# Pooled embedding lookup, chunk-parallel LSTM with seam check, two-layer output head

A Trainium2 kernel in raw Bass, and a series of changes to it. Each change is traced through the code, then its result is given.

Indices are pooled by one-hot histogram matmuls against an embedding table split into three bf16 parts, block by block over 32 blocks of 16 units. The LSTM sequence is cut into 32 chunks that step together: a warm-up run is interleaved with the histogram blocks, a main run follows, and a vote on the chunk seams decides whether runs are repeated. The tensor engine fills PSUM banks for counts, pooled rows, transposes and gates; the scalar and vector engines evacuate them and compute the cell, while GpSimd forms remainders, sums row parts and keeps hidden states. Sync moves indices, weights and input terms by DMA, through DRAM between the warm-up and the later runs. Counting semaphores alone order the engines; `bias` shares its bytes with `wih_sb`, and `bias3` holds the three bias parts.

## The inputs

The reference program's inputs, by name, type and shape:

~~~text
r_diag_idx: int32 [2048, 32, 8]
r_proc_idx: int32 [2048, 32, 8]
L0_rec_embedding: float32 [12500, 128]
L0_rec_W_ih: float32 [2048, 256]
L0_rec_W_hh: float32 [2048, 512]
L0_rec_b_ih: float32 [2048]
L0_rec_b_hh: float32 [2048]
L0_rec_W1: float32 [256, 512]
L0_rec_b1: float32 [256]
L0_rec_W_out: float32 [100, 256]
L0_rec_b_out: float32 [100]
~~~

## The kernel

This version passes the check below.

~~~python
from contextlib import ExitStack
import concourse.bass as bass
from concourse import mybir
ALU = mybir.AluOpType
ACT = mybir.ActivationFunctionType
AX = mybir.AxisListType
F32 = mybir.dt.float32
BF16 = mybir.dt.bfloat16
I32 = mybir.dt.int32
I16 = mybir.dt.int16
P = 128
T = 2048
V, D = 12500, 128
POOLED = 256
MEAN_OVER = 8
HALVES = POOLED // P
ROWS = 2 * T
LO = 128
HI = -(-V // LO)
BLOCK = 128
BLOCKS = ROWS // BLOCK
UNIT = 8
UNITS = BLOCK // UNIT
CODE = LO + HI
TCHUNKS = 7
THI = HI // TCHUNKS
STAGED = 4
GXBUFS = 4
H = 512
G4 = 4 * H
KH = H // P
NJ = H // P
CH = 32
L = T // CH
WARM = 52
TOL = 2.0 ** -19
H2 = 256
C = 100
FIRST = L - WARM
WARM_BLOCKS = WARM // 2
HALF = UNITS // 2
FIRST_STEPS = 3
WARM_END = FIRST_STEPS + WARM_BLOCKS
SPLIT_AT = [[7 * (k // 2) + at[k % 2] for k in range(TCHUNKS)] for at in ((-2, 0), (1, 4), (6, 9))]
BIAS_AT = [28, 31, 32, 35]
GIF, OUTG = (0, 0, 384), (1, 384, 128)
def lstm_kernel(nc, raw_idx, table, w_ih, w_hh, b_ih, b_hh, w1, b1, w_out, b_out, out):
    ctx = ExitStack()
    with ctx:
        def sb(name, shape, dt):
            return ctx.enter_context(nc.sbuf_tensor(name, shape, dt))
        def sem(name):
            return ctx.enter_context(nc.semaphore(name))
        tparts = sb("tparts", [P, 3 * HI * D], BF16)
        counts = sb("counts", [P, 2 * HI * BLOCK], BF16)
        codes = sb("codes", [P, 2 * UNIT * HALVES * CODE], BF16)
        whh = sb("whh", [P, KH * G4], F32)
        wih_sb = sb("wih", [P, 2 * G4], F32)
        bias3 = sb("bias3", [P, G4], BF16)
        raw = sb("raw", [P, 2, BLOCK * HALVES], I32)
        lo2 = sb("lo2", [P, BLOCK * HALVES, 2], I16)
        hi2 = sb("hi2", [P, BLOCK * HALVES, 2], I16)
        ramp = sb("ramp", [P, LO], I16)
        ramp32 = counts[:, 0:2 * LO].bitcast(I32)
        ident = sb("ident", [P, P], F32)
        shift = sb("shift", [P, P], F32)
        biassel = sb("biassel", [P, CH], BF16)
        ones = sb("ones", [P, P], F32)
        xparts = sb("xparts", [P, 2, 3 * D], F32)
        xT_new = sb("xT_new", [P, 2, BLOCK], F32)
        gx_new = sb("gx_new", [P, 2, 4 * P], F32)
        tparts_v = tparts[:, :].rearrange("p (h n d) -> p h n d", n=3, d=D)
        def parts(hi):
            return tparts[:, hi * 3 * D:(hi + 1) * 3 * D]
        def tpart(n, k):
            return tparts_v[:, k * THI:(k + 1) * THI, n, :]
        def cnt(buf):
            return counts[:, buf * HI * BLOCK:(buf + 1) * HI * BLOCK].rearrange("p (h r) -> p h r", r=BLOCK)
        UC = UNIT * HALVES
        def lo_codes(buf):
            at = buf * UC * CODE
            return codes[:, at:at + UC * LO].rearrange("p (c v) -> p c v", v=LO)
        def hi_codes(buf):
            at = buf * UC * CODE + UC * LO
            return codes[:, at:at + UC * HI].rearrange("p (c v) -> p c v", v=HI)
        SW = THI * D
        first_stage = counts[:, HI * BLOCK:HI * BLOCK + 2 * (TCHUNKS - STAGED) * SW].bitcast(F32)
        def stage(k):
            if k < TCHUNKS - STAGED:
                return first_stage[:, k * SW:(k + 1) * SW]
            k -= TCHUNKS - STAGED
            return whh[:, k * SW:(k + 1) * SW]
        def stage_v(k):
            return stage(k).rearrange("p (h d) -> p h d", d=D)
        bias = wih_sb[:, 0:G4]
        wih = wih_sb[:, :].rearrange("p (k n) -> p k n", k=2)
        hs = counts[:, 0:2 * KH * T].bitcast(F32).rearrange("p (k c l) -> p k c l", k=KH, c=CH)
        hs_flat = counts[:, 0:2 * KH * T].bitcast(F32).rearrange("p (k t) -> p k t", k=KH)
        rest = tparts[:, :].bitcast(F32)
        taken = [0]
        def carve(n):
            taken[0] += n
            return rest[:, taken[0] - n:taken[0]]
        def tile(name, n):
            return sb(name, [P, n], F32)[:, :]
        gc = tile("gc", 2 * P)
        sig_if = tile("sig_if", 2 * P)
        products = tile("products", 2 * P)
        tanh_g, c_now = gc[:, 0:P], gc[:, P:2 * P]
        tanh_c = products[:, 0:P]
        sig_o, h_now = (tile(name, P) for name in ("sig_o", "h_now"))
        hT = [tile(f"hT{i}", P) for i in range(2)]
        start = carve(2 * P)
        gx_old = carve(GXBUFS * 4 * P).rearrange("p (m n) -> p m n", m=GXBUFS)
        diff = carve(2 * P)
        sq = carve(2 * P)
        agree = carve(2 * P)
        agree_row = carve(1)
        redo = carve(1).bitcast(I32)
        w1_sb = carve(KH * H2).rearrange("p (k n) -> p k n", k=KH)
        wo_sb = carve(2 * C).rearrange("p (k n) -> p k n", k=2)
        b1_sb = carve(2)
        bo_sb = carve(C)
        h1 = [carve(2 * 512).rearrange("p (m n) -> p m n", m=2) for _ in range(2)]
        out_sb = carve(T // P * C).rearrange("p (n c) -> p n c", c=C)
        whh_v = whh[:, :].rearrange("p (k n) -> p k n", k=KH)
        ps = ctx.enter_context(nc.psum_tensor("ps", [P, 8, 512], F32))
        X_BANK = 4
        T_BANK = 6
        S_BANK = 7
        def xT_ps(par):
            return ps[:, T_BANK, par * BLOCK:(par + 1) * BLOCK]
        hT_ps = ps[:, T_BANK, 2 * P:3 * P]
        seam_ps = ps[:, T_BANK, 2 * P:4 * P]
        votes_ps = ps[0:1, S_BANK, 0:1]
        def early(par):
            return lambda rows, s: ps[rows, S_BANK, 0:3 * P] if s == 0 else ps[rows, X_BANK + par, 3 * P:4 * P]
        def later(par):
            return lambda rows, s: ps[rows, 2 * par + s, 0:(3 * P if s == 0 else P)]
        EVERY = slice(0, P)
        raw_in = [sem(f"raw_in{i}") for i in range(2)]
        decoded = sem("decoded")
        codes_ready = sem("codes_ready")
        counts_full = sem("counts_full")
        counts_out = sem("counts_out")
        x_full = sem("x_full")
        x_out = sem("x_out")
        x_half = sem("x_half")
        x_summed = sem("x_summed")
        xT_full = sem("xT_full")
        xT_out = sem("xT_out")
        gx_full = sem("gx_full")
        gx_out = sem("gx_out")
        gx_kept = [sem(f"gx_kept{i}") for i in range(2)]
        table_in = [sem(f"table_in{k}") for k in range(TCHUNKS)]
        tail_zero = sem("tail_zero")
        top_done, mid_done, low_done = sem("top_done"), sem("mid_done"), sem("low_done")
        rest1_done, rest2_done = sem("rest1_done"), sem("rest2_done")
        ones_set, ident_set, shift_set, biassel_set = (sem(x) for x in ("ones_set", "ident_set", "shift_set",
                                                                         "biassel_set"))
        ramp_ready = sem("ramp_ready")
        blank = sem("blank")
        whh_in, wih_in, bias_in, head_in = sem("whh_in"), sem("wih_in"), sem("bias_in"), sem("head_in")
        bias_zero = sem("bias_zero")
        biassel_zero = sem("biassel_zero")
        bias_split, bias_rest, bias3_zero = sem("bias_split"), sem("bias_rest"), sem("bias3_zero")
        warm_c_zero = sem("warm_c_zero")
        seam1 = sem("seam1")
        seam1_set = sem("seam1_set")
        seam2 = sem("seam2")
        compare = sem("compare")
        compare_step = sem("compare_step")
        agree_sum = sem("agree_sum")
        redo_set = sem("redo_set")
        restarted = sem("restarted")
        start_kept = sem("start_kept")
        h1_full = sem("h1_full")
        h1_ready = sem("h1_ready")
        y_full = sem("y_full")
        y_out = sem("y_out")
        stored = sem("stored")
        gx_dram = nc.dram_tensor("gx_dram", (L, P, 4 * P), F32, kind="Internal").ap()
        class Run:
            def __init__(self, name, keep):
                self.keep = keep
                self.x_in = [sem(f"{name}_x_in{i}") for i in range(GXBUFS)]
                self.full = [sem(f"{name}_full{s}") for s in range(2)]
                self.gates = self.full if keep else [sem(f"{name}_gates{s}") for s in range(2)]
                self.gif = sem(name + "_gif")
                self.tc = sem(name + "_tc")
                self.o = sem(name + "_o")
                self.terms = sem(name + "_terms")
                self.c = sem(name + "_c")
                self.h = sem(name + "_h")
                self.turned = sem(name + "_turned")
                self.hT = sem(name + "_hT")
                self.kept = sem(name + "_kept")
        warm = Run("warm", False)
        main = Run("main", True)
        again = Run("again", True)
        def redo_needed(eng, n):
            eng.wait_ge(redo_set, n + 1)
            return eng.If(eng.value_load(redo[0:1, 0:1], min_val=0, max_val=1) > 0)
        block = ctx.enter_context(nc.Block())
        @block.sync
        def _(sp):
            def load_raw(b, buf):
                sp.dma_start(raw[:, buf, :], raw_idx[b]).then_inc(raw_in[buf], 16)
            load_raw(0, 0)
            load_raw(1, 1)
            full = table[0:(HI - 1) * LO, :].rearrange("(h l) d -> l h d", l=LO)
            for k in range(TCHUNKS):
                if k == 1:
                    sp.wait_ge(bias_zero, 1)
                    for q in range(3):
                        sp.dma_start(bias[32 * q:32 * q + 1, :], b_ih).then_inc(bias_in, 16)
                        sp.dma_start(bias[32 * q + 1:32 * q + 2, :], b_hh).then_inc(bias_in, 16)
                if k < TCHUNKS - 1:
                    sp.dma_start(stage(k).rearrange("p (h d) -> p h d", d=D),
                                 full[:, k * THI:(k + 1) * THI, :]).then_inc(table_in[k], 16)
                else:
                    sp.dma_start(stage(k)[:, 0:(THI - 1) * D].rearrange("p (h d) -> p h d", d=D),
                                 full[:, k * THI:HI - 1, :]).then_inc(table_in[k], 16)
                    sp.wait_ge(tail_zero, 1)
                    sp.dma_start(stage(k)[0:V - (HI - 1) * LO, (THI - 1) * D:THI * D],
                                 table[(HI - 1) * LO:V, :]).then_inc(table_in[k], 16)
            def next_raw(b, buf):
                sp.wait_ge(decoded, 2 * b + 2)
                load_raw(b + 2, buf)
            def keep_gx(s, buf, step):
                sp.wait_ge(gx_out, 2 * s + 2)
                sp.dma_start(gx_dram[step], gx_new[:, buf, :]).then_inc(gx_kept[buf], 16)
            for b in range(3):
                next_raw(b, b % 2)
                if b == 1:
                    sp.wait_ge(low_done, TCHUNKS)
                    sp.dma_start(whh[:, :], w_hh).then_inc(whh_in, 16)
                    sp.wait_ge(bias_split, 4)
                    sp.dma_start(wih_sb[:, :], w_ih).then_inc(wih_in, 16)
            with sp.Fori(0, WARM_BLOCKS // 2) as i:
                for e in range(2):
                    next_raw(2 * i + e + 3, 1 - e)
                    for half in range(2):
                        s = 2 * (2 * i + e) + half
                        keep_gx(s, half, s + FIRST)
            for b in range(WARM_BLOCKS, BLOCKS):
                if b + 5 < BLOCKS:
                    next_raw(b + 3, (b + 3) % 2)
                for half in range(2):
                    keep_gx(2 * b + half, half, 2 * (b - WARM_BLOCKS) + half)
            def load_gx(r, step, m):
                sp.dma_start(gx_old[:, m, :], gx_dram[step]).then_inc(r.x_in[m], 16)
            def run(r, base):
                for m in range(GXBUFS):
                    load_gx(r, m, m)
                with sp.Fori(1, L // GXBUFS) as i:
                    for m in range(GXBUFS):
                        sp.wait_ge(r.full[1], base + GXBUFS * i + m - (GXBUFS - 1))
                        load_gx(r, GXBUFS * i + m, m)
            sp.wait_ge(x_full, BLOCKS)
            for buf in range(2):
                sp.wait_ge(gx_kept[buf], 16 * BLOCKS)
            run(main, 0)
            with redo_needed(sp, 0):
                run(again, 0)
                with redo_needed(sp, 1):
                    with sp.Fori(1, CH - 1) as n:
                        sp.wait_ge(again.full[1], n * L)
                        run(again, n * L)
                sp.nop()
            sp.wait_ge(x_full, BLOCKS)
            sp.dma_start(w1_sb, w1.rearrange("p (k n) -> p k n", k=KH)).then_inc(head_in, 16)
            sp.dma_start(wo_sb, w_out.rearrange("p (k n) -> p k n", k=2)).then_inc(head_in, 16)
            sp.dma_start(b1_sb, b1).then_inc(head_in, 16)
            sp.dma_start(bo_sb[0:1, :], b_out).then_inc(head_in, 16)
            out_v = out.rearrange("(n p) c -> p n c", p=P)
            for n in range(4):
                sp.wait_ge(y_out, 4 * n + 4)
                sp.dma_start(out_v[:, 4 * n:4 * n + 4, :], out_sb[:, 4 * n:4 * n + 4, :]).then_inc(stored, 16)
            sp.wait_ge(stored, 16 * 4)
        @block.tensor
        def _(pe):
            def histogram(b, u, first_block=False):
                lo, hi = lo_codes(u % 2), hi_codes(u % 2)
                pe.wait_ge(codes_ready, b * UNITS + u + 1)
                if not (first_block and u < 2):
                    pe.wait_ge(counts_out, b * UNITS + u - 1)
                for r in range(UNIT):
                    at = HI * (r % 4)
                    for half in range(HALVES):
                        col = r * HALVES + half
                        mm = nc.tensor.matmul(ps[:, 2 * (u % 2) + r // 4, at:at + HI], lo[:, col, :], hi[:, col, :],
                                              start=(half == 0), stop=(half == HALVES - 1))
                mm.then_inc(counts_full, 1)
            def pool_slice(b, par, u, of, table_waits=False):
                if u == 0:
                    pe.wait_ge(counts_out, b * UNITS + UNITS)
                c = cnt(par)
                for hi in range(HI * u // of, HI * (u + 1) // of):
                    if table_waits and (hi % THI == 0 or hi == HI * u // of):
                        pe.wait_ge(low_done, hi // THI + 1)
                    mm = nc.tensor.matmul(ps[:, X_BANK + par, 0:3 * D], c[:, hi, :], parts(hi),
                                          start=(hi == 0), stop=(hi == HI - 1))
                if u == of - 1:
                    mm.then_inc(x_full, 1)
            def quad(j):
                return slice(CH * j, CH * j + CH)
            def bias_part(place, seg):
                s, c0, n = seg
                for j in range(NJ):
                    nc.tensor.matmul(place(quad(j), s), biassel[:, :],
                                     bias3[:, j * 512 + c0:j * 512 + c0 + n], start=True, stop=False)
            def x_part(place, seg, x, ks=(0, 1)):
                s, c0, n = seg
                for k in ks:
                    for j in range(NJ):
                        mm = nc.tensor.matmul(place(quad(j), s), x[:, CH * k:CH * k + CH],
                                              wih[:, k, j * 512 + c0:j * 512 + c0 + n],
                                              start=False, stop=(k == 1))
                return mm
            def h_part(r, place, seg, par, ks=range(KH)):
                s, c0, n = seg
                for k in ks:
                    for j in range(NJ):
                        mm = nc.tensor.matmul(place(quad(j), s), hT[par][:, CH * k:CH * k + CH],
                                              whh_v[:, k, j * 512 + c0:j * 512 + c0 + n],
                                              start=(k == 0 and not r.keep), stop=(k == KH - 1))
                if KH - 1 in ks:
                    mm.then_inc(r.full[s], 1)
            def turn_h(r, s):
                pe.wait_ge(r.h, s + 1)
                nc.tensor.transpose(hT_ps, h_now, ident[:, :]).then_inc(r.turned, 1)
            def turn_x(b, par):
                pe.wait_ge(x_summed, b + 1)
                nc.tensor.transpose(xT_ps(par), xparts[:, par, 0:D], ident[:, :]).then_inc(xT_full, 1)
            def gx_gif(par, x, ks):
                if 0 in ks:
                    bias_part(early(par), GIF)
                mm = x_part(early(par), GIF, x, ks)
                if 1 in ks:
                    mm.then_inc(gx_full, 1)
            def gx_o(par, x):
                bias_part(early(par), OUTG)
                x_part(early(par), OUTG, x).then_inc(gx_full, 1)
            def x_of(par, half):
                return xT_new[:, par, half * 2 * CH:(half + 1) * 2 * CH]
            def beside(u, b, par, steps):
                v, half = u % HALF, u // HALF
                s, place = 2 * b + half, early(1 - par)
                if steps:
                    if v == 0:
                        pe.wait_ge(gx_out, 2 * s + 1)
                        pe.wait_ge(warm.hT, s + 1)
                        h_part(warm, place, GIF, half, (0, 1))
                    if v in (1, 2):
                        h_part(warm, place, GIF, half, (v + 1,))
                if v == 3:
                    if half == 0:
                        pe.wait_ge(x_out, b + 2)
                    elif not steps:
                        pe.wait_ge(gx_out, 2 * s)
                    gx_o(1 - par, x_of(par, half))
                if v == 4 and steps:
                    pe.wait_ge(gx_out, 2 * s + 2)
                    h_part(warm, place, OUTG, half)
                if v == 5:
                    if steps:
                        pe.wait_ge(warm.gif, s + 1)
                    else:
                        pe.wait_ge(gx_out, 2 * s + 1)
                    if half == 1:
                        pe.wait_ge(xT_out, b + 2)
                    gx_gif(1 - par, x_of(half ^ par, 1 - half), (0,))
                if v == 6:
                    gx_gif(1 - par, x_of(half ^ par, 1 - half), (1,))
            def body(b, par, table_waits=False, pool=True, turn=True, x=True, steps=True):
                for u in range(UNITS):
                    histogram(b, u, first_block=not pool)
                    if x and steps and u % HALF == HALF - 1:
                        turn_h(warm, 2 * (b - 3) + u // HALF)
                    if pool:
                        pool_slice(b - 1, 1 - par, u, UNITS, table_waits)
                    if x:
                        beside(u, b - 3, 1 - par, steps)
                    if turn and u == 2:
                        if not steps and b == WARM_END:
                            pe.wait_ge(seam1_set, 1)
                        turn_x(b - 2, par)
            body(0, 0, pool=False, turn=False, x=False)
            body(1, 1, table_waits=True, turn=False, x=False)
            body(2, 0, x=False)
            pe.wait_ge(bias_split, 4)
            pe.wait_ge(bias3_zero, 1)
            pe.wait_ge(biassel_set, 1)
            pe.wait_ge(wih_in, 16)
            pe.wait_ge(xT_out, 1)
            gx_gif(1, x_of(0, 0), (0, 1))
            pe.wait_ge(whh_in, 16)
            with pe.Fori(0, WARM_BLOCKS // 2) as i:
                for e in range(2):
                    body(2 * i + e + 3, 1 - e)
            def seam(done):
                nc.tensor.matmul(seam_ps[:, 0:P], shift[:, :], c_now, start=True, stop=True)
                nc.tensor.matmul(seam_ps[:, P:2 * P], h_now, shift[:, :], start=True, stop=True).then_inc(done, 1)
            pe.wait_ge(warm.hT, WARM + 1)
            pe.wait_ge(shift_set, 1)
            seam(seam1)
            for b in range(WARM_BLOCKS + 3, BLOCKS):
                body(b, b % 2, steps=False)
            def gx(s, seg):
                par = s // 2 % 2
                pe.wait_ge(gx_out, 2 * s - 1 if seg is GIF else 2 * s)
                if seg is GIF:
                    gx_gif(par, x_of(par, s % 2), (0, 1))
                else:
                    gx_o(1 - par, x_of(par, s % 2))
            s = 2 * (BLOCKS - 3)
            pool_slice(BLOCKS - 1, 1, 0, 2)
            turn_x(BLOCKS - 2, 0)
            pe.wait_ge(x_out, BLOCKS - 1)
            gx(s, OUTG)
            gx(s + 1, GIF)
            gx(s + 1, OUTG)
            pool_slice(BLOCKS - 1, 1, 1, 2)
            pe.wait_ge(xT_out, BLOCKS - 1)
            gx(s + 2, GIF)
            pe.wait_ge(x_out, BLOCKS)
            gx(s + 2, OUTG)
            gx(s + 3, GIF)
            turn_x(BLOCKS - 1, 1)
            gx(s + 3, OUTG)
            pe.wait_ge(xT_out, BLOCKS)
            for t in (s + 4, s + 5):
                gx(t, GIF)
                gx(t, OUTG)
            def gx_part(r, place, m, loads):
                pe.wait_ge(r.x_in[m], loads)
                for g, c0, n in (GIF, OUTG):
                    nc.tensor.matmul(place(EVERY, g), ident[:, :], gx_old[:, m, c0:c0 + n], start=True, stop=False)
            def step(r, s, q, loads):
                par = q % 2
                h_part(r, later(par), GIF, par)
                h_part(r, later(par), OUTG, par)
                if loads is not None:
                    gx_part(r, later(1 - par), (q + 1) % GXBUFS, loads)
                turn_h(r, s)
                pe.wait_ge(r.hT, s + 1)
            def run(r, base, turns, begin):
                gx_part(r, later(0), 0, turns + 16)
                begin()
                with pe.Fori(0, L // 4 - 1) as i:
                    for q in range(4):
                        step(r, base + 4 * i + q, q, turns + 16 * i + (32 if q == 3 else 16))
                for q in range(4):
                    step(r, base + L - 4 + q, q, turns + 4 * L if q < 3 else None)
            run(main, 0, 0, lambda: pe.wait_ge(seam1_set, 1))
            def vote(n):
                seam(seam2)
                pe.wait_ge(compare, n + 1)
                nc.tensor.matmul(votes_ps, agree_row, ones[:, 0:1], start=True, stop=True)\
                    .then_inc(agree_sum, 1)
            vote(0)
            pe.wait_ge(main.kept, L + 2)
            with redo_needed(pe, 0):
                pe.wait_ge(restarted, 1)
                run(again, 0, 0, lambda: None)
                vote(1)
                pe.wait_ge(again.kept, L + 2)
                with redo_needed(pe, 1):
                    with pe.Fori(1, CH - 1) as n:
                        seam(seam2)
                        pe.wait_ge(restarted, n + 1)
                        run(again, n * L, n * 4 * L, lambda: None)
                    pe.wait_ge(again.kept, (CH - 1) * L + 2)
                pe.nop()
            pe.wait_ge(head_in, 64)
            def hidden(n):
                for m in range(2):
                    q = 2 * n + m
                    if q >= 4:
                        pe.wait_ge(h1_ready, q - 3)
                    for k in range(KH):
                        mm = nc.tensor.matmul(ps[:, q % 4, :], w1_sb[:, k, m * P:(m + 1) * P],
                                              hs_flat[:, k, 512 * n:512 * n + 512],
                                              start=(k == 0), stop=(k == KH - 1))
                    mm.then_inc(h1_full, 1)
            def head(n):
                pe.wait_ge(h1_ready, 2 * n + 2)
                for t in range(4):
                    y = 4 * n + t
                    if y >= 2:
                        pe.wait_ge(y_out, y - 1)
                    o = ps[:, 4 + y % 2, 0:C]
                    nc.tensor.matmul(o, ones[0:1, :], bo_sb[0:1, :], start=True, stop=False)
                    for m in range(2):
                        mm = nc.tensor.matmul(o, h1[n % 2][:, m, P * t:P * t + P], wo_sb[:, m, :],
                                              start=False, stop=(m == 1))
                    mm.then_inc(y_full, 1)
            hidden(0)
            for n in range(4):
                if n < 3:
                    hidden(n + 1)
                head(n)
        @block.scalar
        def _(act):
            def split(part_n, k):
                if part_n == 0:
                    act.wait_ge(table_in[k], 32 if k == TCHUNKS - 1 else 16)
                else:
                    act.wait_ge((rest1_done, rest2_done)[part_n - 1], k + 1)
                nc.scalar.activation(tpart(part_n, k), stage_v(k), ACT.Copy)\
                    .then_inc((top_done, mid_done, low_done)[part_n], 1)
            def take_counts(b, par, g):
                act.wait_ge(counts_full, b * UNITS + g + 1)
                at = ps[:, 2 * (g % 2):2 * (g % 2) + 2, 0:4 * HI].rearrange("p b (r h) -> p h b r", h=HI)
                nc.scalar.activation(cnt(par)[:, :, g * UNIT:(g + 1) * UNIT].rearrange("p h (b r) -> p h b r", b=2),
                                     at, ACT.Copy).then_inc(counts_out, 1)
            def x_rows_out(b, par):
                act.wait_ge(x_full, b + 1)
                nc.scalar.activation(xparts[:, par, :], ps[:, X_BANK + par, 0:3 * D], ACT.Copy,
                                     scale=1.0 / MEAN_OVER).then_inc(x_out, 1)
            def x_turned_out(b, par):
                act.wait_ge(xT_full, b + 1)
                nc.scalar.activation(xT_new[:, par, :], xT_ps(par), ACT.Copy).then_inc(xT_out, 1)
            def gx_gif_out(s, buf, par, kept):
                if kept is not None:
                    act.wait_ge(gx_kept[buf], kept)
                act.wait_ge(gx_full, 2 * s + 1)
                nc.scalar.activation(gx_new[:, buf, 0:3 * P], early(par)(EVERY, 0), ACT.Copy).then_inc(gx_out, 1)
            def gx_o_out(s, buf, par):
                act.wait_ge(gx_full, 2 * s + 2)
                nc.scalar.activation(gx_new[:, buf, 3 * P:4 * P], early(par)(EVERY, 1), ACT.Copy).then_inc(gx_out, 1)
            def act_gif(r, s, place):
                act.wait_ge(r.gates[0], s + 1)
                nc.scalar.activation(sig_if, place(EVERY, 0)[:, P:3 * P], ACT.Sigmoid)
                nc.scalar.activation(tanh_g, place(EVERY, 0)[:, 0:P], ACT.Tanh).then_inc(r.gif, 1)
            def act_o(r, s, place):
                act.wait_ge(r.gates[1], s + 1)
                nc.scalar.activation(sig_o, place(EVERY, 1), ACT.Sigmoid).then_inc(r.o, 1)
            def act_c(r, s):
                act.wait_ge(r.c, s + 1)
                nc.scalar.activation(tanh_c, c_now, ACT.Tanh).then_inc(r.tc, 1)
            def body(b, par, turn=True, x=True, steps=True, splits=None):
                if turn:
                    x_rows_out(b - 2, par)
                for u in range(UNITS):
                    take_counts(b, par, u)
                    if splits is not None:
                        splits(b * UNITS + u)
                    if turn and u == 3:
                        x_turned_out(b - 2, par)
                    if x:
                        v, half = u % HALF, u // HALF
                        s = 2 * (b - 3) + half
                        if v == 3:
                            if steps:
                                act_gif(warm, s, early(par))
                            gx_o_out(s, half, par)
                        if steps and v == 4:
                            act_c(warm, s)
                        if steps and v == 5:
                            act_o(warm, s, early(par))
                        if v == 6:
                            first = half == 0 and b is FIRST_STEPS
                            gx_gif_out(s + 1, 1 - half, par, None if first else 16 * (b - 3 + half))
                        if v == 7:
                            if steps:
                                act.wait_ge(warm.turned, s + 1)
                                nc.scalar.activation(hT[1 - half], hT_ps, ACT.Copy).then_inc(warm.hT, 1)
            act.wait_ge(ones_set, 1)
            nc.scalar.activation(xparts[:, 0, 0:1], ones[:, 0:1], ACT.Sigmoid)
            nc.scalar.activation(hT[0], ones[:, :], ACT.Copy, scale=0.0).then_inc(warm.hT, 1)
            def split_bias(n):
                rows = (slice(0, 96), slice(32, 64), slice(64, 96), slice(64, 96))[n]
                if n == 0:
                    act.wait_ge(bias_in, 16 * 6)
                else:
                    act.wait_ge(bias_rest, 1 if n < 3 else 2)
                nc.scalar.activation(bias3[rows, :], bias[rows, :], ACT.Copy).then_inc(bias_split, 1)
            def splits(unit):
                for k in range(TCHUNKS):
                    for part_n in range(3):
                        if unit == SPLIT_AT[part_n][k]:
                            split(part_n, k)
                if unit in BIAS_AT:
                    split_bias(BIAS_AT.index(unit))
            split(0, 0)
            body(0, 0, turn=False, x=False, splits=splits)
            act.wait_ge(low_done, TCHUNKS - STAGED)
            body(1, 1, turn=False, x=False, splits=splits)
            body(2, 0, x=False, splits=splits)
            gx_gif_out(0, 0, 1, None)
            body(FIRST_STEPS, 1)
            with act.Fori(0, WARM_BLOCKS // 2 - 1) as i:
                for e in range(2):
                    body(2 * i + e + 4, e)
            body(WARM_BLOCKS + 2, 0)
            for b in range(WARM_BLOCKS + 3, BLOCKS):
                body(b, b % 2, steps=False)
            def gx_out_of(s, seg):
                if seg is GIF:
                    gx_gif_out(s, s % 2, 0, 16 * (s // 2))
                else:
                    gx_o_out(s, s % 2, 1 - s // 2 % 2)
            s = 2 * (BLOCKS - 3)
            x_rows_out(BLOCKS - 2, 0)
            x_turned_out(BLOCKS - 2, 0)
            for t, seg in ((s, OUTG), (s + 1, GIF), (s + 1, OUTG)):
                gx_out_of(t, seg)
            x_rows_out(BLOCKS - 1, 1)
            for t, seg in ((s + 2, GIF), (s + 2, OUTG), (s + 3, GIF)):
                gx_out_of(t, seg)
            x_turned_out(BLOCKS - 1, 1)
            for t, seg in ((s + 3, OUTG), (s + 4, GIF), (s + 4, OUTG), (s + 5, GIF), (s + 5, OUTG)):
                gx_out_of(t, seg)
            def run(r, base):
                with act.Fori(0, L // 2) as i:
                    for par in range(2):
                        s = base + 2 * i + par
                        act_gif(r, s, later(par))
                        act_o(r, s, later(par))
                        act_c(r, s)
            run(main, 0)
            with redo_needed(act, 0):
                run(again, 0)
                with redo_needed(act, 1):
                    with act.Fori(1, CH - 1) as n:
                        run(again, n * L)
                act.nop()
            act.wait_ge(head_in, 64)
            for n in range(4):
                if n >= 2:
                    act.wait_ge(y_full, 4 * (n - 1))
                for m in range(2):
                    q = 2 * n + m
                    act.wait_ge(h1_full, q + 1)
                    nc.scalar.activation(h1[n % 2][:, m, :], ps[:, q % 4, :], ACT.Relu,
                                         bias=b1_sb[:, m:m + 1]).then_inc(h1_ready, 1)
        @block.vector
        def _(dve):
            nc.vector.memset(biassel[:, :], 0.0).then_inc(biassel_zero, 1)
            dve.wait_ge(biassel_zero, 1)
            for q in range(3):
                last = nc.vector.memset(biassel[32 * q:32 * q + 2, :], 1.0)
            last.then_inc(biassel_set, 1)
            dve.wait_ge(ramp_ready, 1)
            nc.vector.tensor_copy(ramp[:, :], ramp32).then_inc(ramp_ready, 1)
            dve.wait_ge(ramp_ready, 2)
            def decode(b, buf):
                dve.wait_ge(raw_in[buf], 16 * b + 16)
                low16 = raw[:, buf, :].bitcast(I16).rearrange("p (c e) -> p c e", e=2)[:, :, 0:1]\
                    .to_broadcast([P, BLOCK * HALVES, 2])
                nc.vector.tensor_scalar(lo2[:, :, :], low16, LO - 1, None, ALU.bitwise_and).then_inc(decoded, 1)
                nc.vector.tensor_scalar(hi2[:, :, :], low16, 7, None, ALU.logical_shift_right).then_inc(decoded, 1)
            def one_hot(codes_v, n, pairs, u):
                c = pairs[:, UC * u:UC * u + UC, :].unsqueeze(2).to_broadcast([P, UC, n // 2, 2])
                r = ramp[:, 0:n].rearrange("p (v e) -> p v e", e=2).unsqueeze(1).to_broadcast([P, UC, n // 2, 2])
                return nc.vector.tensor_tensor(codes_v.rearrange("p c (v e) -> p c v e", e=2), c, r, ALU.is_equal)
            def add_gx(r, s, par, buf, seg):
                g, c0, n = seg
                dve.wait_ge(r.full[g], s + 1)
                at = early(par)(EVERY, g)
                nc.vector.tensor_tensor(at, at, gx_new[:, buf, c0:c0 + n], ALU.add).then_inc(r.gates[g], 1)
            def dve_c(r, s):
                dve.wait_ge(r.gif, s + 1)
                nc.vector.tensor_tensor(products, sig_if, gc, ALU.mult).then_inc(r.terms, 1)
                dve.wait_ge(r.terms, s + 1)
                nc.vector.tensor_tensor(c_now, products[:, 0:P], products[:, P:2 * P], ALU.add).then_inc(r.c, 1)
            def dve_h(r, s):
                dve.wait_ge(r.o, s + 1)
                dve.wait_ge(r.tc, s + 1)
                nc.vector.tensor_tensor(h_now, sig_o, tanh_c, ALU.mult).then_inc(r.h, 1)
            def dve_hT(r, s, par):
                if r.keep:
                    dve.wait_ge(r.kept, s + 1)
                dve.wait_ge(r.turned, s + 1)
                nc.vector.tensor_copy(hT[1 - par], hT_ps).then_inc(r.hT, 1)
            def body(b, buf, turn, steps=True, first=False):
                if not first:
                    dve.wait_ge(codes_ready, b * UNITS)
                decode(turn, buf)
                dve.wait_ge(decoded, 2 * b + 2)
                for u in range(UNITS):
                    if not (first and u < 2):
                        dve.wait_ge(counts_full, b * UNITS + u - 1)
                    one_hot(lo_codes(u % 2), LO, lo2, u)
                    one_hot(hi_codes(u % 2), HI, hi2, u).then_inc(codes_ready, 1)
                    if steps:
                        s = 2 * (b - 3) + u // HALF
                        if u % HALF == 4:
                            add_gx(warm, s, buf, u // HALF, GIF)
                        if u % HALF == 5:
                            dve_c(warm, s)
                        if u % HALF == 6:
                            add_gx(warm, s, buf, u // HALF, OUTG)
                        if u % HALF == 7:
                            dve_h(warm, s)
            nc.vector.memset(c_now, 0.0).then_inc(warm_c_zero, 1)
            nc.vector.memset(bias3[96:128, :], 0.0).then_inc(bias3_zero, 1)
            body(0, 0, 0, steps=False, first=True)
            body(1, 1, 0, steps=False)
            body(2, 0, 1, steps=False)
            dve.wait_ge(warm_c_zero, 1)
            with dve.Fori(0, WARM_BLOCKS // 2) as i:
                for e in range(2):
                    body(2 * i + e + 3, 1 - e, i + 1 + e)
            def from_seam(done):
                nc.vector.tensor_copy(c_now, seam_ps[:, 0:P])
                nc.vector.tensor_copy(hT[0], seam_ps[:, P:2 * P]).then_inc(done, 1)
            dve.wait_ge(seam1, 1)
            from_seam(seam1_set)
            for b in range(WARM_BLOCKS + 3, BLOCKS):
                body(b, b % 2, b // 2, steps=False)
            def run(r, base):
                with dve.Fori(0, L // 2) as i:
                    for par in range(2):
                        s = base + 2 * i + par
                        dve_c(r, s)
                        dve_h(r, s)
                        dve_hT(r, s, par)
            def keep_start(done, n):
                dve.wait_ge(done, n)
                nc.vector.tensor_copy(start[:, 0:P], c_now)
                nc.vector.tensor_copy(start[:, P:2 * P], hT[0]).then_inc(start_kept, 1)
                dve.wait_ge(start_kept, n)
            def vote(n):
                dve.wait_ge(seam2, n + 1)
                nc.vector.tensor_tensor(diff, seam_ps, start, ALU.subtract).then_inc(compare_step, 1)
                dve.wait_ge(compare_step, 3 * n + 1)
                nc.vector.tensor_tensor(sq, diff, diff, ALU.mult).then_inc(compare_step, 1)
                dve.wait_ge(compare_step, 3 * n + 2)
                nc.vector.tensor_scalar(agree, sq, TOL * TOL, None, ALU.is_le).then_inc(compare_step, 1)
                dve.wait_ge(compare_step, 3 * n + 3)
                nc.vector.tensor_reduce(agree_row, agree, AX.X, ALU.add).then_inc(compare, 1)
                dve.wait_ge(agree_sum, n + 1)
                nc.vector.tensor_scalar(redo[0:1, :], votes_ps, float(2 * P * P), None, ALU.is_lt)\
                    .then_inc(redo_set, 1)
            dve.wait_ge(x_full, BLOCKS)
            keep_start(seam1_set, 1)
            run(main, 0)
            vote(0)
            with redo_needed(dve, 0):
                dve.wait_ge(main.kept, L + 2)
                from_seam(restarted)
                keep_start(restarted, 1)
                run(again, 0)
                vote(1)
                with redo_needed(dve, 1):
                    with dve.Fori(1, CH - 1) as n:
                        dve.wait_ge(again.kept, n * L + 2)
                        dve.wait_ge(seam2, n + 2)
                        from_seam(restarted)
                        run(again, n * L)
                dve.nop()
            for y in range(T // P):
                dve.wait_ge(y_full, y + 1)
                nc.vector.tensor_copy(out_sb[:, y, :], ps[:, 4 + y % 2, 0:C]).then_inc(y_out, 1)
        @block.gpsimd
        def _(pool):
            nc.gpsimd.iota(ramp32, pattern=[[1, LO]], base=0, channel_multiplier=0).then_inc(ramp_ready, 1)
            nc.gpsimd.memset(bias, 0.0).then_inc(bias_zero, 1)
            nc.gpsimd.memset(stage(TCHUNKS - 1)[:, (THI - 1) * D:THI * D], 0.0).then_inc(tail_zero, 1)
            nc.gpsimd.memset(ident[:, :], 0.0).then_inc(blank, 1)
            nc.gpsimd.memset(shift[:, :], 0.0).then_inc(blank, 1)
            nc.gpsimd.memset(ones[:, :], 1.0).then_inc(ones_set, 1)
            pool.wait_ge(blank, 2)
            nc.gpsimd.affine_select(out=ident[:, :], in_=ident[:, :], compare_op=ALU.not_equal, fill=1.0,
                                    base=0, pattern=[[-1, P]], channel_multiplier=1).then_inc(ident_set, 1)
            nc.gpsimd.affine_select(out=shift[:, :], in_=shift[:, :], compare_op=ALU.not_equal, fill=1.0,
                                    base=1, pattern=[[-1, P]], channel_multiplier=1).then_inc(blank, 1)
            pool.wait_ge(blank, 3)
            nc.gpsimd.memset(shift[:, :].rearrange("p (j c) -> p j c", c=CH)[:, :, 0:1], 0.0).then_inc(shift_set, 1)
            def rest(n, k, wait, done):
                pool.wait_ge(wait, k + 1)
                nc.gpsimd.tensor_tensor(stage_v(k), stage_v(k), tpart(n, k), ALU.subtract).then_inc(done, 1)
            for step in range(TCHUNKS + 1):
                if step < TCHUNKS:
                    rest(0, step, top_done, rest1_done)
                if step >= 1:
                    rest(1, step - 1, mid_done, rest2_done)
            for part_n, rows in enumerate((slice(0, 96), slice(64, 96))):
                pool.wait_ge(bias_split, (1, 3)[part_n])
                nc.gpsimd.tensor_tensor(bias[rows, :], bias[rows, :], bias3[rows, :], ALU.subtract).then_inc(bias_rest, 1)
            def sum_parts(b, par):
                pool.wait_ge(x_out, b + 1)
                top, mid, low = (xparts[:, par, n * D:(n + 1) * D] for n in range(3))
                nc.gpsimd.tensor_tensor(mid, mid, low, ALU.add).then_inc(x_half, 1)
                pool.wait_ge(x_half, b + 1)
                nc.gpsimd.tensor_tensor(top, top, mid, ALU.add).then_inc(x_summed, 1)
            pool.wait_ge(bias_rest, 2)
            with pool.Fori(0, BLOCKS // 2) as i:
                for par in range(2):
                    sum_parts(2 * i + par, par)
            def keep(r, l, par):
                if r.keep:
                    nc.gpsimd.tensor_copy(hs[:, :, :, bass.ds(l, 1)],
                                          hT[1 - par].rearrange("p (k c) -> p k c", k=KH).unsqueeze(3))\
                        .then_inc(r.kept, 1)
            def keep_last(r, l, par):
                if r.keep:
                    h = hT[1 - par].rearrange("p (k c) -> p k c", k=KH).unsqueeze(3)
                    one = ones[:, :].rearrange("p (k c) -> p k c", k=KH).unsqueeze(3)
                    nc.gpsimd.tensor_tensor(hs[:, :, :, l:l + 1], h, one, ALU.mult).then_inc(r.kept, 1)
            def run(r, base):
                with pool.Fori(0, L // 2 - 1) as i:
                    for par in range(2):
                        pool.wait_ge(r.hT, base + 2 * i + par + 1)
                        keep(r, 2 * i + par, par)
                for par in range(2):
                    pool.wait_ge(r.hT, base + L - 1 + par)
                    keep_last(r, L - 2 + par, par)
            pool.sem_inc(main.kept, 2)
            run(main, 0)
            with redo_needed(pool, 0):
                pool.sem_inc(again.kept, 2)
                run(again, 0)
                with redo_needed(pool, 1):
                    with pool.Fori(1, CH - 1) as n:
                        run(again, n * L)
                pool.nop()
def kernel(r_diag_idx, r_proc_idx, L0_rec_embedding, L0_rec_W_ih, L0_rec_W_hh, L0_rec_b_ih, L0_rec_b_hh,
           L0_rec_W1, L0_rec_b1, L0_rec_W_out, L0_rec_b_out):
    import numpy as np
    import concourse.bacc as bacc
    from concourse.bass_utils import run_bass_kernel_spmd
    def a(x):
        return np.asarray(x)
    idx = np.stack([a(r_diag_idx), a(r_proc_idx)]).reshape(2, CH, BLOCKS, 2, HALVES, P)
    idx = np.roll(idx.transpose(2, 5, 3, 0, 1, 4), -(FIRST // 2), axis=0)
    order = [2, 0, 1, 3]
    def gates(w):
        return w.reshape(4, NJ, P, -1)[order].transpose(1, 0, 2, 3).reshape(G4, -1)
    def tall(w):
        n = w.shape[0]
        return w.reshape(n, -1, P).transpose(2, 1, 0).reshape(P, -1)
    arrays = {
        "raw_idx": idx.reshape(BLOCKS, P, BLOCK * HALVES),
        "table": a(L0_rec_embedding),
        "w_ih": tall(gates(a(L0_rec_W_ih))),
        "w_hh": tall(gates(a(L0_rec_W_hh))),
        "b_ih": gates(a(L0_rec_b_ih)).reshape(1, G4),
        "b_hh": gates(a(L0_rec_b_hh)).reshape(1, G4),
        "w1": tall(a(L0_rec_W1)),
        "b1": a(L0_rec_b1).reshape(2, P).T,
        "w_out": tall(a(L0_rec_W_out)),
        "b_out": a(L0_rec_b_out).reshape(1, C),
    }
    arrays = {name: np.ascontiguousarray(x) for name, x in arrays.items()}
    nc = bacc.Bacc("TRN2", target_bir_lowering=False, num_devices=1)
    args = [nc.dram_tensor(name, x.shape, mybir.dt.from_np(x.dtype), kind="ExternalInput").ap()
            for name, x in arrays.items()]
    out = nc.dram_tensor("out", (T, C), F32, kind="ExternalOutput").ap()
    lstm_kernel(nc, *args, out)
    got = run_bass_kernel_spmd(nc, [arrays], core_ids=[0])
    return got.results[0]["out"]
~~~

## The check

Each version is built for the chip and then run in the instruction-level simulator with its race detector on. The run must end, and the outputs must be finite and agree with the reference within bounds. A version can fail by a data race (a PSUM bank conflict among them), a semaphore race, a deadlock, NaN or inf, wrong values, a read of memory that it has not written, or a refusal by the build. The simulator fills memory that was never written with NaN and refuses most reads of bytes that still belong to an earlier tile.

## Change 1, to the kernel above

~~~diff
--- before.py
+++ after.py
@@ -389,7 +389,7 @@
             body(0, 0, pool=False, turn=False, x=False)
             body(1, 1, table_waits=True, turn=False, x=False)
             body(2, 0, x=False)
-            pe.wait_ge(bias_split, 4)
+            pe.wait_ge(bias_split, 3)
             pe.wait_ge(bias3_zero, 1)
             pe.wait_ge(biassel_set, 1)
             pe.wait_ge(wih_in, 16)
~~~

The change lowers the tensor engine's wait on `bias_split` before the first `gx_gif` from 4 to 3, leaving the other waits there as they were. Two things are to be checked: whether the fourth `split_bias` write, to `bias3[64:96]`, is complete before any `bias_part` matmul reads `bias3`, and whether the wait on `wih_in` orders that write through the sync engine's own wait on `bias_split`.

`bias3[64:96]` is last written by `split_bias(3)`, which waits for `bias_rest` to reach 2. GpSimd gives that second increment only behind its own wait for `bias_split` 3, so three increments are already in, and the fourth is attached to this scalar copy and fires when it completes. On the tensor engine, bodies 0, 1 and 2 run with `x=False`, so `beside` is not called there. The first `bias_part` is inside `gx_gif(1, x_of(0, 0), (0, 1))`, behind the lowered wait and four others. Taken alone, the count 3 would leave the fourth write open.

`wih_in` is raised once, by 16, by `sp.dma_start(wih_sb[:, :], w_ih)`. Directly in front of that transfer stands `sp.wait_ge(bias_split, 4)`, so sync does not issue it before the fourth copy is complete. `pe.wait_ge(wih_in, 16)` can therefore be met only when `bias_split` is 4. Every tensor-engine read of `bias3` stays behind the last write, and the lower count asks for nothing that does not arrive.

Verdict: it passes the check.

Result: the version passed the check.

## Change 2, on top of change 1

~~~diff
--- before.py
+++ after.py
@@ -371,7 +371,7 @@
                     if half == 1:
                         pe.wait_ge(xT_out, b + 2)
                     gx_gif(1 - par, x_of(half ^ par, 1 - half), (0,))
-                if v == 6:
+                if v == 7:
                     gx_gif(1 - par, x_of(half ^ par, 1 - half), (1,))
             def body(b, par, table_waits=False, pool=True, turn=True, x=True, steps=True):
                 for u in range(UNITS):
~~~

The change moves the second half of `gx_gif`, the `ks=(1,)` matmuls that increment `gx_full`, from `v == 6` to `v == 7` in `beside`. Two things are to be checked: whether the tensor engine can reach `v == 7` without anything the scalar engine issues after `gx_gif_out` at `v == 6`, and whether the `S_BANK` partial sum and `xT_new` stay untouched until those matmuls run.

At `v == 6` the scalar engine runs `take_counts` and then stops in `gx_gif_out`, which needs the increment on the moved matmuls. Tensor unit `v == 7` starts with `histogram`, whose `counts_out` wait reaches back to `v == 5`; the codes it needs wait for histograms through `v == 5`. In warm steps `turn_h` follows and needs `warm.h`. `dve_h` takes `warm.tc` from `act_c` at `v == 4` and `warm.o` from `act_o` at `v == 5`. All of these stand ahead of `gx_gif_out`, so the matmuls are reached and no circle forms.

Between `v == 5` and `v == 7` the tensor engine writes banks 0 to 3, bank 4 or 5, and bank 6; `S_BANK` is 7. `add_gx` and `act_gif` on bank 7 are over, because `v == 5` waits for `warm.gif`, and `gx_gif_out` waits for `gx_full`.

The `xT_new` slot being read is rewritten only after a later `turn_x`, at `u == 2` of a later body or behind the last body. The Trainium skill, "TensorE: Matmul & The Clock Gate", states that matmuls complete in program order, so the reads are done.

Verdict: it passes the check.

Result: the version passed the check.

## Change 3, on top of change 1

~~~diff
--- before.py
+++ after.py
@@ -42,7 +42,6 @@
 FIRST_STEPS = 3
 WARM_END = FIRST_STEPS + WARM_BLOCKS
 SPLIT_AT = [[7 * (k // 2) + at[k % 2] for k in range(TCHUNKS)] for at in ((-2, 0), (1, 4), (6, 9))]
-BIAS_AT = [28, 31, 32, 35]
 GIF, OUTG = (0, 0, 384), (1, 384, 128)
 def lstm_kernel(nc, raw_idx, table, w_ih, w_hh, b_ih, b_hh, w1, b1, w_out, b_out, out):
     ctx = ExitStack()
@@ -235,7 +234,7 @@
                 if b == 1:
                     sp.wait_ge(low_done, TCHUNKS)
                     sp.dma_start(whh[:, :], w_hh).then_inc(whh_in, 16)
-                    sp.wait_ge(bias_split, 4)
+                    sp.wait_ge(bias_split, 3)
                     sp.dma_start(wih_sb[:, :], w_ih).then_inc(wih_in, 16)
             with sp.Fori(0, WARM_BLOCKS // 2) as i:
                 for e in range(2):
@@ -444,7 +443,8 @@
                 if loads is not None:
                     gx_part(r, later(1 - par), (q + 1) % GXBUFS, loads)
                 turn_h(r, s)
-                pe.wait_ge(r.hT, s + 1)
+                if loads is not None:
+                    pe.wait_ge(r.hT, s + 1)
             def run(r, base, turns, begin):
                 gx_part(r, later(0), 0, turns + 16)
                 begin()
@@ -570,25 +570,25 @@
             act.wait_ge(ones_set, 1)
             nc.scalar.activation(xparts[:, 0, 0:1], ones[:, 0:1], ACT.Sigmoid)
             nc.scalar.activation(hT[0], ones[:, :], ACT.Copy, scale=0.0).then_inc(warm.hT, 1)
-            def split_bias(n):
-                rows = (slice(0, 96), slice(32, 64), slice(64, 96), slice(64, 96))[n]
-                if n == 0:
-                    act.wait_ge(bias_in, 16 * 6)
-                else:
-                    act.wait_ge(bias_rest, 1 if n < 3 else 2)
-                nc.scalar.activation(bias3[rows, :], bias[rows, :], ACT.Copy).then_inc(bias_split, 1)
+            def split_biases():
+                act.wait_ge(bias_in, 16 * 6)
+                nc.scalar.activation(bias3[0:96, :], bias[0:96, :], ACT.Copy).then_inc(bias_split, 1)
+                act.wait_ge(bias_rest, 1)
+                nc.scalar.activation(bias3[32:64, :], bias[32:64, :], ACT.Copy)
+                nc.scalar.activation(bias3[64:96, :], bias[64:96, :], ACT.Copy).then_inc(bias_split, 1)
+                act.wait_ge(bias_rest, 2)
+                nc.scalar.activation(bias3[64:96, :], bias[64:96, :], ACT.Copy).then_inc(bias_split, 1)
             def splits(unit):
                 for k in range(TCHUNKS):
                     for part_n in range(3):
                         if unit == SPLIT_AT[part_n][k]:
                             split(part_n, k)
-                if unit in BIAS_AT:
-                    split_bias(BIAS_AT.index(unit))
             split(0, 0)
             body(0, 0, turn=False, x=False, splits=splits)
             act.wait_ge(low_done, TCHUNKS - STAGED)
             body(1, 1, turn=False, x=False, splits=splits)
-            body(2, 0, x=False, splits=splits)
+            split_biases()
+            body(2, 0, x=False)
             gx_gif_out(0, 0, 1, None)
             body(FIRST_STEPS, 1)
             with act.Fori(0, WARM_BLOCKS // 2 - 1) as i:
@@ -779,7 +779,7 @@
                 if step >= 1:
                     rest(1, step - 1, mid_done, rest2_done)
             for part_n, rows in enumerate((slice(0, 96), slice(64, 96))):
-                pool.wait_ge(bias_split, (1, 3)[part_n])
+                pool.wait_ge(bias_split, part_n + 1)
                 nc.gpsimd.tensor_tensor(bias[rows, :], bias[rows, :], bias3[rows, :], ALU.subtract).then_inc(bias_rest, 1)
             def sum_parts(b, par):
                 pool.wait_ge(x_out, b + 1)
@@ -787,7 +787,6 @@
                 nc.gpsimd.tensor_tensor(mid, mid, low, ALU.add).then_inc(x_half, 1)
                 pool.wait_ge(x_half, b + 1)
                 nc.gpsimd.tensor_tensor(top, top, mid, ALU.add).then_inc(x_summed, 1)
-            pool.wait_ge(bias_rest, 2)
             with pool.Fori(0, BLOCKS // 2) as i:
                 for par in range(2):
                     sum_parts(2 * i + par, par)
~~~

The change gathers the bias splitting into `split_biases` before `body(2, ...)` with three `bias_split` increments, adjusts its waits, drops the `bias_rest` wait before `sum_parts`, and skips a run's last `hT` wait in `step`. Two things are to be checked: whether the three-count `bias_split` handshake orders every access to `bias` and `bias3`, and whether `dve_hT` has read `hT_ps` before `seam` writes `seam_ps`.

`split_biases` raises `bias_split` to 1 after `bias3[0:96]`, to 2 after `bias3[64:96]`, and to 3 after the last copy of those rows. GpSimd subtracts behind 1 and behind 2, and the scalar engine waits for `bias_rest` 1 and 2 before its next copies. Sync and the tensor engine wait for 3. The uncounted `bias3[32:64]` copy stands ahead in ScalarE's strict FIFO queue. `sum_parts` needs `x_out` 1, which `body(2, ...)` gives after the `bias_rest` 2 wait. This place holds.

At `s == 63` of `main`, `loads` is `None`. `turn_h` transposes into `hT_ps`, bank 6 columns `2 * P:3 * P`, and `main.turned` becomes 64. `dve_hT` reads `hT_ps` once `turned` and `kept` have reached 64. The tensor engine no longer waits for `main.hT` 64 and enters `vote(0)`, where `seam(seam2)` writes `seam_ps`, bank 6 columns `2 * P:4 * P`.

`pe.wait_ge(main.kept, L + 2)` comes only after that. The seam matmuls and the vector read are unordered on one bank, which "PSUM — Partial Sum Buffer" in the Trainium skill forbids, and the first matmul also overwrites the very columns being read.

Verdict: it fails with a data race.

Result: the version failed with a data race.

~~~text
PsumBankConflict: PSUM bank conflict (core 0): DVE READ(ps) and the earlier PE WRITE(ps) both use PSUM bank 6, partitions 0-31, and nothing orders them: the earlier instruction is PE instruction #16856 and engine DVE is only synchronized with PE instructions through #16854. Two engines may not access one 2048-byte PSUM bank within the same 32-partition quadrant at the same time, reads included and whether or not their bytes overlap (here partitions 0-127 on PE and 0-127 on DVE): the bank is one single-ported RAM per partition and the hardware does not arbitrate. On trn2 the NEFF runs to completion and NRT reports TRAINIUM_NC_ERROR_TYPE_PSUM_COLLISION (NRT_EXEC_COMPLETED_WITH_ERR, code 1004), a colliding read can return corrupted data and a colliding Activation or DVE write is mostly dropped; measured for every pairing of a PE write, an Activation read or write and a DVE read or write in one block, clean across quadrants and across banks. Order the two with a semaphore wait, or put them on different banks. (neuron-cc's scheduler fences such pairs, in a pass concourse does not run; Tile serializes the accesses to each PSUM bank.)
[cut]
~~~

## Change 4, on top of change 1

~~~diff
--- before.py
+++ after.py
@@ -42,7 +42,6 @@
 FIRST_STEPS = 3
 WARM_END = FIRST_STEPS + WARM_BLOCKS
 SPLIT_AT = [[7 * (k // 2) + at[k % 2] for k in range(TCHUNKS)] for at in ((-2, 0), (1, 4), (6, 9))]
-BIAS_AT = [28, 31, 32, 35]
 GIF, OUTG = (0, 0, 384), (1, 384, 128)
 def lstm_kernel(nc, raw_idx, table, w_ih, w_hh, b_ih, b_hh, w1, b1, w_out, b_out, out):
     ctx = ExitStack()
@@ -235,7 +234,7 @@
                 if b == 1:
                     sp.wait_ge(low_done, TCHUNKS)
                     sp.dma_start(whh[:, :], w_hh).then_inc(whh_in, 16)
-                    sp.wait_ge(bias_split, 4)
+                    sp.wait_ge(bias_split, 3)
                     sp.dma_start(wih_sb[:, :], w_ih).then_inc(wih_in, 16)
             with sp.Fori(0, WARM_BLOCKS // 2) as i:
                 for e in range(2):
@@ -360,10 +359,10 @@
                     elif not steps:
                         pe.wait_ge(gx_out, 2 * s)
                     gx_o(1 - par, x_of(par, half))
-                if v == 4 and steps:
+                if v == 5 and steps:
                     pe.wait_ge(gx_out, 2 * s + 2)
                     h_part(warm, place, OUTG, half)
-                if v == 5:
+                if v == 6:
                     if steps:
                         pe.wait_ge(warm.gif, s + 1)
                     else:
@@ -371,7 +370,7 @@
                     if half == 1:
                         pe.wait_ge(xT_out, b + 2)
                     gx_gif(1 - par, x_of(half ^ par, 1 - half), (0,))
-                if v == 6:
+                if v == 7:
                     gx_gif(1 - par, x_of(half ^ par, 1 - half), (1,))
             def body(b, par, table_waits=False, pool=True, turn=True, x=True, steps=True):
                 for u in range(UNITS):
@@ -570,25 +569,25 @@
             act.wait_ge(ones_set, 1)
             nc.scalar.activation(xparts[:, 0, 0:1], ones[:, 0:1], ACT.Sigmoid)
             nc.scalar.activation(hT[0], ones[:, :], ACT.Copy, scale=0.0).then_inc(warm.hT, 1)
-            def split_bias(n):
-                rows = (slice(0, 96), slice(32, 64), slice(64, 96), slice(64, 96))[n]
-                if n == 0:
-                    act.wait_ge(bias_in, 16 * 6)
-                else:
-                    act.wait_ge(bias_rest, 1 if n < 3 else 2)
-                nc.scalar.activation(bias3[rows, :], bias[rows, :], ACT.Copy).then_inc(bias_split, 1)
+            def split_biases():
+                act.wait_ge(bias_in, 16 * 6)
+                nc.scalar.activation(bias3[0:96, :], bias[0:96, :], ACT.Copy).then_inc(bias_split, 1)
+                act.wait_ge(bias_rest, 1)
+                nc.scalar.activation(bias3[32:64, :], bias[32:64, :], ACT.Copy)
+                nc.scalar.activation(bias3[64:96, :], bias[64:96, :], ACT.Copy).then_inc(bias_split, 1)
+                act.wait_ge(bias_rest, 2)
+                nc.scalar.activation(bias3[64:96, :], bias[64:96, :], ACT.Copy).then_inc(bias_split, 1)
             def splits(unit):
                 for k in range(TCHUNKS):
                     for part_n in range(3):
                         if unit == SPLIT_AT[part_n][k]:
                             split(part_n, k)
-                if unit in BIAS_AT:
-                    split_bias(BIAS_AT.index(unit))
             split(0, 0)
             body(0, 0, turn=False, x=False, splits=splits)
             act.wait_ge(low_done, TCHUNKS - STAGED)
             body(1, 1, turn=False, x=False, splits=splits)
-            body(2, 0, x=False, splits=splits)
+            split_biases()
+            body(2, 0, x=False)
             gx_gif_out(0, 0, 1, None)
             body(FIRST_STEPS, 1)
             with act.Fori(0, WARM_BLOCKS // 2 - 1) as i:
@@ -779,7 +778,7 @@
                 if step >= 1:
                     rest(1, step - 1, mid_done, rest2_done)
             for part_n, rows in enumerate((slice(0, 96), slice(64, 96))):
-                pool.wait_ge(bias_split, (1, 3)[part_n])
+                pool.wait_ge(bias_split, part_n + 1)
                 nc.gpsimd.tensor_tensor(bias[rows, :], bias[rows, :], bias3[rows, :], ALU.subtract).then_inc(bias_rest, 1)
             def sum_parts(b, par):
                 pool.wait_ge(x_out, b + 1)
@@ -787,7 +786,6 @@
                 nc.gpsimd.tensor_tensor(mid, mid, low, ALU.add).then_inc(x_half, 1)
                 pool.wait_ge(x_half, b + 1)
                 nc.gpsimd.tensor_tensor(top, top, mid, ALU.add).then_inc(x_summed, 1)
-            pool.wait_ge(bias_rest, 2)
             with pool.Fori(0, BLOCKS // 2) as i:
                 for par in range(2):
                     sum_parts(2 * i + par, par)
~~~

The change gathers the bias splitting into `split_biases` with three `bias_split` increments, drops the `bias_rest` wait before `sum_parts`, and moves the output-gate `h_part` and both `gx_gif` halves one unit later in `beside`. Two things are to be checked: whether the new counts order every access to `bias` and `bias3`, and whether the scalar and vector engines' waits can still be met with the later units.

`SPLIT_AT` ends at unit 27, so every table split stands ahead of `split_biases`. In `split_biases`, count 1 follows the copy of rows 0:96, count 2 the second copy of rows 64:96, count 3 the last. GpSimd subtracts behind 1 and 2; the scalar engine waits for `bias_rest` 1 and 2 before reading the remainders or rewriting `bias3`. The uncounted rows 32:64 copy precedes them in the queue that the Trainium skill, "PSUM — Partial Sum Buffer", calls strict FIFO. Sync's load over `bias` and the tensor engine both wait for 3. `x_out` 1 comes from `body(2, ...)`, behind the `bias_rest` 2 wait, so `sum_parts` still follows the second subtraction.

Tensor unit 5 needs `counts_out` only through unit 3 and `gx_out` from scalar unit 3, so `h_part` raises `warm.full[1]`. Vector unit 6 adds and frees `act_o` in scalar unit 5. Unit 6 needs `warm.gif`, from scalar unit 3. Unit 7 needs counts through unit 5 and `warm.h`, which rests on `act_c` and `act_o`. Its `gx_gif` half then frees `gx_gif_out` in scalar unit 6. No wait closes a circle.

Verdict: it passes the check.

Result: the version passed the check.

## Change 5, on top of change 1

~~~diff
--- before.py
+++ after.py
@@ -779,7 +779,7 @@
                 if step >= 1:
                     rest(1, step - 1, mid_done, rest2_done)
             for part_n, rows in enumerate((slice(0, 96), slice(64, 96))):
-                pool.wait_ge(bias_split, (1, 3)[part_n])
+                pool.wait_ge(bias_split, part_n + 1)
                 nc.gpsimd.tensor_tensor(bias[rows, :], bias[rows, :], bias3[rows, :], ALU.subtract).then_inc(bias_rest, 1)
             def sum_parts(b, par):
                 pool.wait_ge(x_out, b + 1)
~~~

The change makes the GpSimd engine's second bias subtraction wait for `bias_split` 2 instead of 3, while `split_bias` still increments it four times. Two things are to be checked: whether `bias3[64:96]` already holds the part that this subtraction must take away, and whether `split_bias(2)` has finished reading `bias[64:96]` before the subtraction overwrites it in place.

`split_bias(0)` copies `bias[0:96]` into `bias3[0:96]`, count 1. The first subtraction leaves the remainder in `bias[0:96]` and raises `bias_rest` to 1. `split_bias(1)` copies only rows 32:64, count 2. Rows 64:96 receive their second part from `split_bias(2)`, whose increment is the third. With `part_n + 1` the second subtraction may start at 2, when `bias3[64:96]` can still hold the first part, already taken away.

`split_bias(2)` stands at unit 32 and waits for `bias_rest` 1, which `split_bias(1)` has already waited for; it reads `bias[64:96]`. The second subtraction writes `bias[64:96]` in place and is released by the count from unit 31. The scalar engine's wait for `bias_rest` 2 comes only in `split_bias(3)`. So the scalar read and the GpSimd write of the same rows have no order in either direction.

`split_bias(2)` also writes the `bias3[64:96]` that the subtraction reads, with no order either. Its read of `bias[64:96]`, inside `wih_sb`, comes ahead of that write and is the first unordered access: a data race.

Verdict: it fails with a data race.

Result: the version failed with a data race.

~~~text
RaceCondition: Single-core race (core 0)
READ(wih) without proper synchronization with prior op WRITE(wih) which is Pool instruction #30, but this READ is only synchronized with Pool instructions through #29.
Prior Instruction I-7121 :  PL TensorTensor wait:S[bias_split]>=2 out=[dt.float32@wih_set+262144:[[4096, 32], [1, 2048]]] in=[dt.float32@wih_set+262144:[[4096, 32], [1, 2048]], dt.bfloat16@bias3_set+131072:[[2048, 32], [1, 2048]]] op=AluOpType.subtract  update:S[bias_rest]++1
Current Instruction I-5532 : ACT Activation wait:S[bias_rest]>=1 out=[dt.bfloat16@bias3_set+131072:[[2048, 32], [1, 2048]]] in=[dt.float32@wih_set+262144:[[4096, 32], [1, 2048]], 0, 1, 0] func=ActivationFunctionType.Copy  update:S[bias_split]++1
~~~

## Change 6, on top of change 4

~~~diff
--- before.py
+++ after.py
@@ -359,10 +359,10 @@
                     elif not steps:
                         pe.wait_ge(gx_out, 2 * s)
                     gx_o(1 - par, x_of(par, half))
-                if v == 5 and steps:
+                if v == 4 and steps:
                     pe.wait_ge(gx_out, 2 * s + 2)
                     h_part(warm, place, OUTG, half)
-                if v == 6:
+                if v == 5:
                     if steps:
                         pe.wait_ge(warm.gif, s + 1)
                     else:
@@ -370,7 +370,7 @@
                     if half == 1:
                         pe.wait_ge(xT_out, b + 2)
                     gx_gif(1 - par, x_of(half ^ par, 1 - half), (0,))
-                if v == 7:
+                if v == 6:
                     gx_gif(1 - par, x_of(half ^ par, 1 - half), (1,))
             def body(b, par, table_waits=False, pool=True, turn=True, x=True, steps=True):
                 for u in range(UNITS):
@@ -530,11 +530,11 @@
                 act.wait_ge(gx_full, 2 * s + 2)
                 nc.scalar.activation(gx_new[:, buf, 3 * P:4 * P], early(par)(EVERY, 1), ACT.Copy).then_inc(gx_out, 1)
             def act_gif(r, s, place):
-                act.wait_ge(r.gates[0], s + 1)
+                act.wait_ge(r.full[0], s + 1)
                 nc.scalar.activation(sig_if, place(EVERY, 0)[:, P:3 * P], ACT.Sigmoid)
                 nc.scalar.activation(tanh_g, place(EVERY, 0)[:, 0:P], ACT.Tanh).then_inc(r.gif, 1)
             def act_o(r, s, place):
-                act.wait_ge(r.gates[1], s + 1)
+                act.wait_ge(r.full[1], s + 1)
                 nc.scalar.activation(sig_o, place(EVERY, 1), ACT.Sigmoid).then_inc(r.o, 1)
             def act_c(r, s):
                 act.wait_ge(r.c, s + 1)
~~~

The change returns the output-gate `h_part` and both `gx_gif` halves to one unit earlier in `beside`, and makes `act_gif` and `act_o` wait on `r.full` instead of `r.gates`. Two things are to be checked: whether every wait around the moved units can be met, and whether in warm steps `add_gx` has finished with the gate columns in PSUM before `act_gif` and `act_o` read them.

In warm steps tensor unit 4 waits for `gx_out` at `2 * s + 2`, given by `gx_o_out` in scalar unit 3 from the `gx_o` of tensor unit 3. Unit 5 waits for `warm.gif`, also from scalar unit 3, and unit 6 finishes `gx_gif` for `gx_gif_out` in scalar unit 6. `act_gif` needs `warm.full[0]` from tensor unit 2, and `act_o` needs `warm.full[1]` from unit 4. Every wait around the moved units can be met.

`Run("warm", False)` keeps `gates` apart from `full`. At vector unit 4, `add_gx` waits for `warm.full[0]`, adds `gx_new` in place into `S_BANK`, bank 7, columns `0:3 * P`, and raises `warm.gates[0]`. `act_gif` now waits for the same `r.full[0]` and reads those columns.

In the first warm step count 1 releases both engines, and neither waits for the other. The scalar sigmoid reads bank 7 while the vector engine may be writing it: a data race, with gates that can lack their input term. `act_o` has the same fault on the output-gate columns, but its add is in vector unit 6, so bank 7 is met first.

Verdict: it fails with a data race.

Result: the version failed with a data race.

~~~text
PsumBankConflict: PSUM bank conflict (core 0): Activation READ(ps) and the earlier DVE WRITE(ps) both use PSUM bank 7, partitions 0-31, and nothing orders them: the earlier instruction is DVE instruction #122 and engine Activation is only synchronized with DVE instructions through #119. Two engines may not access one 2048-byte PSUM bank within the same 32-partition quadrant at the same time, reads included and whether or not their bytes overlap (here partitions 0-127 on DVE and 0-127 on Activation): the bank is one single-ported RAM per partition and the hardware does not arbitrate. On trn2 the NEFF runs to completion and NRT reports TRAINIUM_NC_ERROR_TYPE_PSUM_COLLISION (NRT_EXEC_COMPLETED_WITH_ERR, code 1004), a colliding read can return corrupted data and a colliding Activation or DVE write is mostly dropped; measured for every pairing of a PE write, an Activation read or write and a DVE read or write in one block, clean across quadrants and across banks. Order the two with a semaphore wait, or put them on different banks. (neuron-cc's scheduler fences such pairs, in a pass concourse does not run; Tile serializes the accesses to each PSUM bank.)
[cut]
~~~
